# A change to a kernel

A Trainium2 kernel in raw Bass. Each change is traced through the code before it is run; then its result is given, and at the end why.

## The inputs

From the reference program:

~~~python
kernel_name = 'mk_recurrent_d1_jaxref_r4_18acc3'
_drawn_inputs = setup_inputs
def setup_inputs(seed: int=0):
    np.random.seed(seed)
    _w = jnp.asarray
    def _L0_attn_setup():
        import jax, jax.numpy as jnp
        import numpy as np
        B, T, V, D = (4, 512, 512, 128)
        key = jax.random.key(seed)
        ks = jax.random.split(key, 8)
        x = jax.random.normal(ks[0], (B, T, V), dtype=jnp.float32)
        Wq = 0.02 * jax.random.normal(ks[1], (V, D), dtype=jnp.float32)
        Wk = 0.02 * jax.random.normal(ks[2], (3, V, D), dtype=jnp.float32)
        Wv = 0.02 * jax.random.normal(ks[3], (3, V, D), dtype=jnp.float32)
        Wo = 0.02 * jax.random.normal(ks[4], (D, V), dtype=jnp.float32)
        Wg = 0.02 * jax.random.normal(ks[5], (V, 3), dtype=jnp.float32)
        decay_logits = jnp.array([0.0, 3.0, 5.0], dtype=jnp.float32)
        out_scale = jnp.float32(0.1)
        return {'x': x, 'Wq': Wq, 'Wk': Wk, 'Wv': Wv, 'Wo': Wo, 'Wg': Wg, 'decay_logits': decay_logits, 'out_scale': out_scale}
    _L0_attn_in = _L0_attn_setup()
    def _L0_ffn_setup():
        import jax, jax.numpy as jnp
        import numpy as np
        HIDDEN = 512
        INTER = 1376
        LUT_SIZE = 16
        def _ghost_linear(x, idx, lut):
            w = lut[idx]
            return jnp.einsum('bsh,oh->bso', x, w)
        key = jax.random.key(seed)
        k_x, k_lut, k_g, k_u, k_d = jax.random.split(key, 5)
        x = jax.random.normal(k_x, (2, 1024, HIDDEN), dtype=jnp.float32)
        lut = jax.random.normal(k_lut, (LUT_SIZE,), dtype=jnp.float32) * 0.02
        gate_idx = jax.random.randint(k_g, (INTER, HIDDEN), 0, LUT_SIZE, dtype=jnp.int32)
        up_idx = jax.random.randint(k_u, (INTER, HIDDEN), 0, LUT_SIZE, dtype=jnp.int32)
        down_idx = jax.random.randint(k_d, (HIDDEN, INTER), 0, LUT_SIZE, dtype=jnp.int32)
        return {'x': x, 'lut': lut, 'gate_idx': gate_idx, 'up_idx': up_idx, 'down_idx': down_idx}
    _L0_ffn_in = _L0_ffn_setup()
    _d = {'L0_attn_x': _L0_attn_in['x'], 'L0_attn_Wq': _L0_attn_in['Wq'], 'L0_attn_Wk': _L0_attn_in['Wk'], 'L0_attn_Wv': _L0_attn_in['Wv'], 'L0_attn_Wo': _L0_attn_in['Wo'], 'L0_attn_Wg': _L0_attn_in['Wg'], 'L0_attn_decay_logits': _L0_attn_in['decay_logits'], 'L0_attn_out_scale': _L0_attn_in['out_scale'], 'L0_ffn_lut': _L0_ffn_in['lut'], 'L0_ffn_gate_idx': _L0_ffn_in['gate_idx'], 'L0_ffn_up_idx': _L0_ffn_in['up_idx'], 'L0_ffn_down_idx': _L0_ffn_in['down_idx']}
    _x0 = _d['L0_attn_x']
    _d['L0_attn_x'] = jax.random.normal(jax.random.fold_in(jax.random.key(seed), 1), (8, 1024, 512), dtype=_x0.dtype)
    del _x0
    return _d
def setup_inputs(seed=0):
    import zlib
    import numpy as np
    out = dict(_drawn_inputs(seed))
    spreads = {}
    factors = {}
    for name, (base, spread) in spreads.items():
        noise = np.random.default_rng([zlib.crc32(name.encode()), seed]).standard_normal(out[name].shape)
        drawn = base * np.exp(spread * noise) if base else spread * noise
        out[name] = jnp.asarray(drawn.astype(out[name].dtype))
    for name, factor in factors.items():
        out[name] = (out[name] * factor).astype(out[name].dtype)
    return out
~~~

## The kernel

This version passes the check below. Parts that the changes do not touch are left out, as marked.

~~~python
from contextlib import ExitStack
import concourse.bass as bass
from concourse import mybir
ALU = mybir.AluOpType
ACT = mybir.ActivationFunctionType
AX = mybir.AxisListType
F32 = mybir.dt.float32
F16 = mybir.dt.float16
I32 = mybir.dt.int32
P = 128
BANK = 512
GT = 4
GRP = GT * P
NLUT = 16
CG = 4
QR = P // CG
XP = 9
WP = 8
FP = 14
TP = 14
QP = -14
SP = -16
HP = -(5 + 2 * WP + XP)
def attention_ffn_kernel(nc, x, idx, lut, wq, wk, wv, wo, wg, decay_logits, out_scale, out):
    NTOK, V = x.shape
    D = wq.shape[1]
    NH = wk.shape[0]
    KC = V // P
    F = 1376
    FC = -(-F // P)
    FM = [min(P, F - m * P) for m in range(FC)]
    T = 1024
    NB = NTOK // T
    GPB = T // GRP
    assert GPB == 2 and KC == 4 and D == P and V == BANK and NH == 3
    NBLK = idx.shape[0]
    UNR = 3
    SLOTS = 6
    HALF = GRP // 2
    HV = V // 2
    NSET = -(-FC // 2)
    NP = 7
    NPG = NSET * NP
    MS = [[m for m in (2 * s, 2 * s + 1) if m < FC] for s in range(NSET)]
    MW = [P * len(ms) for ms in MS]
    A11, S2, S1, S3, A12, S4, A22 = range(NP)
    A21 = NP
    T1, T2, T3, T4 = range(4)
    OP = [-QP, -QP, -QP - SP, XP]
    W_DOWN = 2 * KC * F
    assert NBLK * BANK >= W_DOWN + FC * V
    QKV = (1 + 2 * NH) * D + NH
    CK, CV, CGT = D, (1 + NH) * D, (1 + 2 * NH) * D
    HD = NH * D
    VB = [2, 3, 0, 1]
    TILES = [0, 2, 1, 3]
    DOWN = [3, 2, 1, 0]
    whole = W_DOWN // BANK + 1
    NDIR = 5
    UNITS = [("down", b) for b in range(whole, whole + NDIR)]
    SETS = [5, 2, 3, 4, 1, 0]
    BASE = {}
    for s in SETS:
        if s == NSET - 1:
            BASE[s] = len(UNITS) - 1
            UNITS += [("last", 1), ("last", 0)]
        else:
            BASE[s] = len(UNITS)
            UNITS += [("quad", s, A21), ("quad", s, A22), ("quad", s, A11), ("quad", s, A12)]
            UNITS.append(("down", whole + NDIR + SETS.index(s) - 1))
    UNITS.append(("ends",))
    NU = len(UNITS)
    EARLY = {s: n // 2 for n, s in enumerate(SETS)}
    def spans(c, col, w):
        found = []
        while w:
            n = min(w, BANK - col % BANK)
            found.append((c, col // BANK, col % BANK, n))
            c, col, w = c + n, col + n, w - n
        return found
    COLUMNS = {"ends": [(NU - 1, 0, W_DOWN, 2 * P), (NU - 1, 2 * P, (whole + 10) * BANK, 2 * P)]}
    COLUMNS[NSET - 1] = [(UNITS.index(("last", up)), k * P, (up * KC + k) * F + 2 * P * (NSET - 1), P)
                         for up in (1, 0) for k in range(KC)]
    for s in range(NSET - 1):
        COLUMNS[s] = [(UNITS.index(("quad", s, op)), k * 2 * P, (up * KC + k0 + k) * F + 2 * P * s, 2 * P)
                      for op, up, k0 in ((A21, 1, 0), (A22, 1, 2), (A11, 0, 0), (A12, 0, 2)) for k in range(2)]
    NCAST = {key: sum(len(spans(*cols[1:])) for cols in columns) for key, columns in COLUMNS.items()}
    SUM = {S1: (A21, 1, A22), S3: (A11, -1, A21), S2: (S1, -1, A11), S4: (S2, -1, A12)}
    SUMT = {T1: ("B12", -1, "B11"), T3: ("B22", -1, "B12"), T2: (T1, -1, "B22"), T4: (T2, 1, "B21")}
    CHAINED = (S2, S4)
    CHAINEDT = (T2, T4)
    PIECES = {}
    for s in SETS:
        for op, a, b in ((S4, 6, 7), (S1, 2, 3), (S3, 3, 4), (S2, 4, 5)):
            PIECES.setdefault(BASE[s] + a, []).append((s, op, 0))
            PIECES.setdefault(BASE[s] + b, []).append((s, op, 1))
    for op, u in ((T1, 23), (T2, 25), (T4, 27), (T3, 29)):
        PIECES.setdefault(u, []).append((None, op, 0))
        PIECES.setdefault(u + 1, []).append((None, op, 1))
    for j, u in enumerate((15, 17, 19, 21)):
        PIECES.setdefault(u, []).append(("x", j, 0))
        PIECES.setdefault(u + 1, []).append(("x", j, 1))
    PIECES.setdefault(14, []).append(("fade", 0, 0))
    PIECES.setdefault(22, []).append(("squares", 0, 0))
    for p in PIECES.values():
        p.sort(key=lambda piece: -piece[2])
    LATE = 2
    ORDERED = [piece for u in range(NU + LATE) for piece in PIECES.get(u, ())]
    NTH = {piece: n for n, piece in enumerate(ORDERED)}
    def bank_of(s, op):
        if s in (None, "x", "fade", "squares"):
            return 3
        return 2 if op == S3 else SETS.index(s) % 2
    BUSY = {}
    before = {}
    for n, (s, op, part) in enumerate(ORDERED):
        BUSY[s, op, part] = before.get(bank_of(s, op), 0)
        before[bank_of(s, op)] = n + 1
    STORED, HELD = [], {}
    n = 0
    for u in UNITS:
        if u[0] == "last":
            n += 4
            for op in ((A11, A12), (A21, A22))[u[1]]:
                HELD[NSET - 1, op] = n
        else:
            n += 4 if u[0] == "ends" else 2
            if u[0] == "quad":
                HELD[u[1], u[2]] = n
        STORED.append(n)
    LAG = 3
    WRITES = {}
    for s in SETS:
        for op, u in ((A22, 1), (A11, 2), (A12, 3), (S1, 3), (S3, 4), (S2, 5), (S4, 7)):
            WRITES.setdefault(BASE[s] + u + SLOTS + LAG, []).append((s, op))
    with ExitStack() as ctx:
        def sb(name, shape, dt):
            return ctx.enter_context(nc.sbuf_tensor(name, shape, dt))
        def ps(name, dt=F32):
            return ctx.enter_context(nc.psum_tensor(name, [P, BANK], dt))
        def sem(name):
            return ctx.enter_context(nc.semaphore(name))
        wd_hi = sb("wd_hi", [P, FC * V], F16)
        wd_lo = sb("wd_lo", [P, FC * V], F16)
        a_hi = sb("a_hi", [P, KC, QKV], F16)
        a_lo = sb("a_lo", [P, KC, QKV], F16)
        wo_hi = sb("wo_hi", [P, V], F16)
        wo_lo = sb("wo_lo", [P, V], F16)
        ring = sb("ring", [P, 2, NP, 2, BANK], F16)
        x_sb = sb("x_sb", [P, 2, GT, V], F32)
        xp = sb("xp", [P, 2, V], F32)
        xhat_half = sb("xhat_half", [P, GT, 2, V], F16)
        xt = sb("xt", [P, 2, 2 * KC, GRP], F16)
        xt_hi, xt_lo = xt[:, :, 0:KC], xt[:, :, KC:2 * KC]
        tt = sb("tt", [P, 4, HV], F32)
        chalf = sb("chalf", [P, 2, 2, 4 * HV], F16)
        xtc = sb("xtc", [P, 16, HALF], F16)
        q32 = sb("q32", [P, GRP], F32)
        state = sb("state", [P, HD], F32)
        faded = sb("faded", [P, HD], F32)
        mixed = sb("mixed", [P, D], F32)
        mixed_half = sb("mixed_half", [P, 2, 2, D], F16)
        plus = sb("plus", [P, P], F16)
        minus = sb("minus", [P, P], F16)
        mask = sb("mask", [P, NH, P], F32)
        flip = mixed
        fade_row = faded[:, :].rearrange("p (h t) -> p h t", h=NH)
        ones = mixed
        fade_rows = nc.dram_tensor("fade_rows", [P, NH, 2 * P], F32, kind="Internal")
        fade_s = sb("fade_s", [P, NH], F32)
        codes16 = nc.dram_tensor("codes16", [NU, QR, CG * BANK], F16, kind="Internal")
        blocks = nc.dram_tensor("blocks", [NSET, NP, P, 2, BANK], F16, kind="Internal")
        fade_t = sb("fade_t", [P, NH], F32)
        fade_tile = sb("fade_tile", [P, NH], F32)
        decay = sb("decay", [P, NH], F32)
        dlog = sb("dlog", [P, NH], F32)
        oscale = sb("oscale", [P, 1], F32)
        fade_q = sb("fade_q", [P, NH], F32)
        fade_v = sb("fade_v", [P, NH], F32)
        nhalf = sb("nhalf", [P, GT], F32)
        WO, LUT = 4, 5
        amax = sb("amax", [P, 6], F32)
        gsum = sb("gsum", [P, 5], F32)
        ebits = sb("ebits", [P, 6], I32)
        up_e = sb("up_e", [P, 6], I32)
        down_e = sb("down_e", [P, 6], I32)
        hf_e = sb("hf_e", [P, 2], I32)
        scale_up = sb("scale_up", [P, 6], I32)
        scale_down = sb("scale_down", [P, 6], I32)
        scale_hf = sb("scale_hf", [P, 2], I32)
        row_max = sb("row_max", [P, 1], F32)
        row_e = sb("row_e", [P, 1], I32)
        row_up = sb("row_up", [P, 1], I32)
        row_down = sb("row_down", [P, 1], I32)
        row_out = sb("row_out", [P, GT], F32)
        stats = sb("stats", [P, GT, 6], F32)
        moments = sb("moments", [P, GT, 2], F32)
        var = sb("var", [P, GT], F32)
        rstd = sb("rstd", [P, GT], F32)
        logit = sb("logit", [P, GT, NH], F32)
        lmax = sb("lmax", [P, GT], F32)
        lsub = sb("lsub", [P, GT, NH], F32)
        lexp = sb("lexp", [P, GT, NH], F32)
        lsum = sb("lsum", [P, GT], F32)
        lrs = sb("lrs", [P, GT], F32)
        gate = sb("gate", [P, GT, NH], F32)
        gate_t = sb("gate_t", [P, GT, NH], F32)
        lutrow = sb("lutrow", [P, NLUT], F32)
        lutcol = sb("lutcol", [P, CG], F32)
        quad = sb("quad", [P, CG], F32)
        lutpick = sb("lutpick", [P, CG, CG], F32)
        lut_sc = sb("lut_sc", [P, CG], F32)
        lut_hi = sb("lut_hi", [P, CG], F16)
        lut_hi32 = sb("lut_hi32", [P, CG], F32)
        lut_lo32 = sb("lut_lo32", [P, CG], F32)
        pidx = sb("pidx", [P, 1], I32)
# ... lines 217 to 222 left out
        HB = FC * GRP * 2
# ... lines 224 to 232 left out
        def halves(k, **dims):
            return at[k].bitcast(F16).rearrange("p (s j c) -> p s j c", s=2, **dims)
# ... lines 235 to 240 left out
        XC, YC, ZC, SC = (cb[:, 0], cb[:, 1]), cb[:, 2], cb[:, 3], cb[:, 4]
# ... lines 242 to 255 left out
        for half in (xt[:, 1].rearrange("p k t -> p (k t)"), chalf[:, :, :, :].rearrange("p a s v -> p (a s v)")):
            codes += [half[:, n:n + CG * BANK].rearrange("p (q c) -> p q c", q=CG) for n in (0, CG * BANK)]
        assert len(codes) == SLOTS
        def landed(b):
            return 16 * (b // SLOTS + (b % SLOTS >= NDIR))
        FB = [ps("F1"), ps("F2"), ps("F3"), ps("F4")]
        B = [ps("B0"), ps("B1"), ps("B2"), ps("B3")]
        LUHI = [FB[0], FB[1]]
        LULO = [FB[2], FB[3]]
        s_x = [sem("x_in0"), sem("x_in1")]
        s_y = [sem(f"y_out{t}") for t in range(GT)]
        s_first = [sem(f"first_codes{u}") for u in range(NDIR)]
        s_idx = [sem(f"codes_in{u}") for u in range(SLOTS)]
        s_cast_down = [sem(f"down_codes_cast{n}") for n in range(NSET - 1)]
        s_cast_set = {s: sem(f"set_codes_cast{s}") for s in SETS}
        s_cast_ends = sem("end_codes_cast")
        s_w = sem("qkv_in")
# ... lines 273 to 293 left out
        s_psum = sem("sum_in_psum")
        s_sum = sem("sum_stored")
# ... lines 296 to 301 left out
        s_xh = sem("xhat_ready")
        s_xhi = sem("xhat_hi_ready")
        s_xlo = sem("xhat_lo_ready")
        s_xt = [sem(f"xt_in{t}") for t in range(GT)]
        s_tt = sem("x_sums_ready")
        s_th = sem("x_sums_hi_ready")
        s_tl = sem("x_sums_lo_ready")
        s_xtc = sem("x_sums_in")
        s_pqk = sem("qk_in_psum")
        s_q32 = sem("q_ready")
        s_qk = sem("qk_hi_ready")
        s_qkl = sem("qk_lo_ready")
        s_pv = sem("v_in_psum")
        s_v = sem("v_hi_ready")
        s_vl = sem("v_lo_ready")
        s_lg = sem("logits_ready")
        s_vb = sem("vb_ready")
        s_vbh = sem("vb_hi_ready")
        s_vbl = sem("vb_lo_ready")
        s_sm = sem("softmax_step")
        s_exp = sem("exp_ready")
        s_kn = sem("k_nat_in")
        s_psc = sem("scores_in_psum")
        s_pr = sem("probs_ready")
        s_prh = sem("probs_hi_ready")
        s_prl = sem("probs_lo_ready")
        s_pat = sem("retrieved_in_psum")
        s_mix = sem("gated_ready")
        s_rs = sem("row_scale_step")
        s_pu = sem("update_in_psum")
        s_fade = sem("state_faded")
        s_st = sem("state_ready")
        s_bl = [sem(f"blend_in{t}") for t in range(GT)]
        s_go = sem("transposes_let_go")
        s_pp = sem("product_in_psum")
        s_e1 = sem("first_copied")
        s_u2 = sem("u2_ready")
        s_u4 = sem("u4_ready")
        s_c22 = sem("c22_ready")
        s_c12 = sem("c12_ready")
        s_c21 = sem("c21_ready")
        s_sg1 = sem("silu1_ready")
        s_sg2 = sem("silu2_ready")
        s_h1 = sem("h1_ready")
        s_h2 = sem("h2_ready")
        s_hh1 = sem("h1_hi_ready")
        s_hh2 = sem("h2_hi_ready")
        s_hl1 = sem("h1_lo_ready")
        s_hl2 = sem("h2_lo_ready")
        s_pf = sem("ffn_in_psum")
        s_pso = sem("attn_in_psum")
        s_g = sem("g_ready")
        s_y1 = sem("product_ready")
        s_yr = sem("y_ready")
        x_v = x.rearrange("(n t p) v -> n p t v", t=GT, p=P)
        out_v = out.rearrange("(n t p) v -> n p t v", t=GT, p=P)
        f_up = scale_up[:, :].bitcast(F32)
        f_down = scale_down[:, :].bitcast(F32)
        f_hf = scale_hf[:, :].bitcast(F32)
        SCORES = {2: 0, 12: 1, 24: 2, 34: 3}
        RETRIEVE = {6: 0, 17: 1, 29: 2}
        PROBS = {3: 0, 13: 1, 25: 2}
        LOWPR = {4: 0, 14: 1, 26: 2}
        MIX = {11: 0, 18: 1, 32: 2}
        UPDATE = {9: 0, 18: 1, 30: 2}
        ROWS1 = {16: 0, 24: 1}
        ROWS2 = {17: 0, 25: 1}
        BLEND = {20: 0, 28: 1}
        EXP, GATES = 0, 4
        XHAT = {10: 0, 12: 1, 26: 2, 27: 3}
        XLOW = {11: 0, 13: 1, 27: 2, 28: 3}
        XPOSE = {15: 0, 17: 1, 31: 2, 32: 3}
        XSUM = {16: 0, 29: 1}
        XSUMHI = {20: 0, 33: 1}
        XSUMLO = {22: 0}
        PARTS = ((0, CK), (CK, CV), (CV, CGT), (CGT, QKV))
        NSM = 6
        NMIX = 2 * NH
        NRS = 8
        NTT = 4
        MATS = [0, 1, 2, 3, WO]
        SQUARE_AT = {17: 0, 18: 1, 19: 2, 20: 3, 21: WO}
        HIGH_AT = {25: 0, 26: 1, 27: 2, 28: 3, 29: WO}
        LOW_AT = {29: 0, 30: 1, 31: 2, 32: 3, 33: WO}
        SCALES_AT = 26
        NORM_AT = 8
        XHAT_AT = {13: 0, 14: 1, 16: 2, 17: 3}
        XLOW_AT = {14: 0, 15: 1, 17: 2, 18: 3}
        X_AT = 7
        WEIGHTS_AT = {12: 0, 13: 1, 14: 2, 15: 3}
        FREE = 1
        def row_group(i, g):
            return i * GPB + (GPB - 1 - g)
        def width(s):
            return 2 * MW[s]
        def held(s, op, hl):
            if s is not None:
                return (a21 if op == A21 else ring[:, s % 2, op])[:, hl, 0:width(s)]
            if op in SUMT:
                return xtc[:, 8 * hl + 2 * op:8 * hl + 2 * op + 2, :]
            k, c = 2 * (op[1] == "2"), HALF * (op[2] == "2")
            return xt[:, 0, KC * hl + k:KC * hl + k + 2, c:c + HALF]
        block = ctx.enter_context(nc.Block())
        @block.sync
        def _(sp):
            for t in range(GT):
                sp.sem_inc(s_y[t], 16 * FREE)
            for par in range(2):
                for p in range(NP):
                    sp.sem_inc(s_ring[par][p], 16 * FREE)
            sp.sem_inc(s_xtc, 32 * FREE)
            for t in range(GT):
                sp.sem_inc(s_xt[t], 16 * FREE)
            sp.dma_start(lutrow[:, :], lut.partition_broadcast(P)).then_inc(s_small, 16)
            sp.dma_start(dlog[:, :], decay_logits.partition_broadcast(P)).then_inc(s_par, 16)
            sp.dma_start(oscale[:, :], out_scale.partition_broadcast(P)).then_inc(s_par, 16)
            def load_x(par, rows):
                for t in DOWN:
                    sp.dma_start(x_sb[:, par, t], x_v[rows][:, t]).then_inc(s_x[par], 16)
            def load_weights(n):
                if n == 0:
                    sp.dma_start(a32[:, :, 0:D], wq.rearrange("(c p) d -> p c d", p=P)).then_inc(s_w, 16)
                    sp.dma_start(a32[:, :, CGT:QKV], wg.rearrange("(c p) d -> p c d", p=P)).then_inc(s_w, 16)
                    sp.dma_start(wo32[:, :], wo).then_inc(s_wo, 16)
                else:
                    h = n - 1
                    sp.dma_start(a32[:, :, CK + h * D:CK + (h + 1) * D],
                                 wk[h].rearrange("(c p) d -> p c d", p=P)).then_inc(s_w, 16)
                    sp.dma_start(a32[:, :, CV + h * D:CV + (h + 1) * D],
                                 wv[h].rearrange("(c p) d -> p c d", p=P)).then_inc(s_w, 16)
            def transpose(dst, src, done):
                sp.sem_inc(s_go, 1)
                sp.dma_start_transpose(dst, src).then_inc(done, 16)
            def transpose_x(par, j, n):
                t = TILES[j]
                sp.wait_ge(s_xlo, n)
                transpose(xt[:, par, :, t * P:(t + 1) * P], xhat_half[:, t].rearrange("p s v -> p (s v)"), s_xt[t])
            def load_codes(b):
                u = UNITS[b]
                if u[0] == "down":
                    sp.wait_ge(s_cast_down[u[1] - whole - NDIR], 16)
                elif u[0] == "ends":
                    sp.wait_ge(s_cast_ends, 16 * NCAST["ends"])
                else:
                    s = u[1] if u[0] == "quad" else NSET - 1
                    sp.wait_ge(s_cast_set[s], 16 * NCAST[s])
                if b >= SLOTS:
                    sp.wait_ge(s_oh, CG * (b - SLOTS + 1))
                rows = codes16[b].unsqueeze(1).broadcast_to([QR, CG, CG * BANK])
                sp.dma_start(codes[b % SLOTS].rearrange("p q c -> p (q c)"), rows).then_inc(s_idx[b % SLOTS], 16)
            def write_block(s, op):
                if (s, op) in HELD:
                    sp.wait_ge(s_wst, HELD[s, op])
                else:
                    sp.wait_ge(s_sum, NTH[s, op, 1] + 1)
                w = width(s)
                sp.dma_start(blocks[s, op][:, :, 0:w], ring[:, s % 2, op, :, 0:w]).then_inc(s_wr[s % 2][op], 16)
            for b in range(NDIR, NU + SLOTS + LAG + LATE + 1):
                if b < NU:
                    load_codes(b)
                if b == X_AT:
                    load_x(0, row_group(0, 0))
                if b in WEIGHTS_AT:
                    load_weights(WEIGHTS_AT[b])
                for s, op in WRITES.get(b, ()):
                    write_block(s, op)
            sp.wait_ge(s_oh, CG * NU)
            def load_block(s, op):
                w = width(s)
                sp.dma_start(ring[:, s % 2, op, :, 0:w], blocks[s, op][:, :, 0:w]).then_inc(s_ring[s % 2][op], 16)
            def group(i, g, last):
                gi = i * GPB + g
                if not last:
                    nxt = row_group(i + (g + 1) // GPB, (g + 1) % GPB)
                    for t in DOWN:
                        sp.wait_ge(s_y[t], 16 * (gi + FREE))
                        sp.sem_inc(s_go, 1)
                        sp.dma_start(x_sb[:, 1 - g, t], x_v[nxt][:, t]).then_inc(s_x[1 - g], 16)
                sp.wait_ge(s_qkl, gi * (1 + NH) + 1 + NH)
                for s, half in enumerate((qk_hi, qk_lo)):
                    transpose(k_nat[:, s], half[:, 1:].rearrange("p j t -> p (j t)"), s_kn)
                def blend(n):
                    t = DOWN[n]
                    sp.wait_ge(s_rs, (gi * GT + n + 2) * NRS)
                    transpose(blend_t[:, t], mixed_half[:, n % 2].rearrange("p s d -> p (s d)"), s_bl[t])
                for n in range(NPG):
                    s, op = n // NP, n % NP
                    if s + 2 < NSET or not last:
                        sp.wait_ge(s_pp, gi * NPG + n + 1)
                        load_block((s + 2) % NSET, op)
                    if n in XPOSE and not last:
                        transpose_x(1 - g, XPOSE[n], gi * GT + GT + XPOSE[n] + 1)
                    if n in BLEND:
                        blend(BLEND[n])
                if not last:
                    for pair in range(2):
                        sp.wait_ge(s_tl, gi * 2 + pair + 1)
                        transpose(xtc[:, :, pair * P:(pair + 1) * P], chalf[:, pair].rearrange("p s v -> p (s v)"),
                                  s_xtc)
                for d, t in enumerate(DOWN):
                    if d < 2:
                        blend(GT - 2 + d)
                    sp.wait_ge(s_yr, gi * GT + d + 1 + FREE)
                    sp.sem_inc(s_go, 1)
                    sp.dma_start(out_v[row_group(i, g)][:, t], x_sb[:, g, t]).then_inc(s_y[t], 16)
            for par in range(2):
                for p in range(NP):
                    sp.wait_ge(s_wr[par][p], 16 * NSET // 2)
            with sp.Fori(0, NB - 1) as i:
                for g in range(GPB):
                    group(i, g, False)
            for g in range(GPB):
                group(NB - 1, g, g == GPB - 1)
            for t in range(GT):
                sp.wait_ge(s_y[t], 16 * (NB * GPB + FREE))
        @block.gpsimd
        def _(pool):
            G_ = nc.gpsimd
            pool.sem_inc(s_hl1, 2 * FREE)
            pool.sem_inc(s_hl2, 2 * FREE)
            pool.sem_inc(s_tt, 2 * NTT * FREE)
            def load_direct(b):
                rows = idx[UNITS[b][1]].rearrange("p q c -> p (q c)").unsqueeze(1).broadcast_to([QR, CG, CG * BANK])
                pool.dma_start(codes[b].rearrange("p q c -> p (q c)"), rows).then_inc(s_first[b], 16)
            for b in range(UNR):
                load_direct(b)
            def cast(u, c, col, w, done):
                for c, b, at0, n in spans(c, col, w):
                    pool.dma_start(codes16[u].rearrange("r (q c) -> (r q) c", q=CG)[:, c:c + n],
                                   idx[b].rearrange("r q c -> (r q) c")[:, at0:at0 + n]).then_inc(done, 16)
            def cast_down(n):
                b = whole + NDIR + n
                pool.dma_start(codes16[UNITS.index(("down", b))],
                               idx[b].rearrange("p q c -> p (q c)")).then_inc(s_cast_down[n], 16)
            G_.iota(pidx[:, :], pattern=[[0, 1]], base=0, channel_multiplier=1).then_inc(s_const, 1)
            G_.memset(eye4, 0.0).then_inc(s_cstep, 1)
            G_.memset(nhalf[:, :], -0.5).then_inc(s_cstep, 1)
            G_.memset(plus[:, :], 0.0).then_inc(s_cstep, 1)
            G_.memset(minus[:, :], 0.0).then_inc(s_cstep, 1)
# ... lines 541 to 549 left out
            def cast_set(s):
                for u, c, col, w in COLUMNS[s]:
                    cast(u, c, col, w, s_cast_set[s])
            for b in range(UNR, NDIR):
                load_direct(b)
            cast_set(SETS[0])
            for n in range(1, NSET):
                cast_set(SETS[n])
                cast_down(n - 1)
            for u, c, col, w in COLUMNS["ends"]:
# ... lines 560 to 580 left out
            def heads(ap):
                return ap.rearrange("p (h c) -> p h c", h=NH)
# ... lines 583 to 587 left out
                def low1(s):
                    c, M, w = gi * NSET + s + 1, FM[MS[s][0]], len(MS[s])
                    ms = slice(2 * s, 2 * s + w)
                    pool.wait_ge(s_hh1, c)
                    G_.tensor_tensor(h_lo[0:M, ms, 0:HALF], XC[s % 2][0:M, 0:w], h_hi[0:M, ms, 0:HALF],
                                     ALU.subtract).then_inc(s_hl1, 1)
                def low2(s):
                    c, M, w = gi * NSET + s + 1, FM[MS[s][0]], len(MS[s])
                    ms = slice(2 * s, 2 * s + w)
                    pool.wait_ge(s_hh2, c)
                    G_.tensor_tensor(h_lo[0:M, ms, HALF:GRP], SC[0:M, 0:w], h_hi[0:M, ms, HALF:GRP],
                                     ALU.subtract).then_inc(s_hl2, 1)
                def low_probs(n):
                    pool.wait_ge(s_prh, gi * GT + n + 1)
                    G_.tensor_tensor(pr_half[:, 1], probs[:, :], pr_half[:, 0], ALU.subtract).then_inc(s_prl, 1)
                    if n == GT - 1 and g == GPB - 1:
                        return
                    pool.wait_ge(s_prl, gi * GT + n + 1)
                    pool.wait_ge(s_st, gi * GT + n + 1)
                    G_.tensor_tensor(heads(faded[:, :]), heads(state[:, :]),
                                     fade_tile[:, :].unsqueeze(2).broadcast_to([P, NH, P]), ALU.mult).then_inc(s_fade, 1)
                def x_low(j):
                    t = TILES[j]
                    pool.wait_ge(s_xhi, gi * GT + GT + j + 1)
                    G_.tensor_tensor(xhat_half[:, t, 1], xp[:, j % 2], xhat_half[:, t, 0],
                                     ALU.subtract).then_inc(s_xlo, 1)
                def x_sums(pair):
                    c0 = (gi * 2 + 2 + pair) * NTT
                    b11, b21 = xp[:, 0, 0:HV], xp[:, 0, HV:V]
                    b12, b22 = xp[:, 1, 0:HV], xp[:, 1, HV:V]
                    pool.wait_ge(s_xh, gi * GT + GT + 2 * pair + 2)
                    G_.tensor_tensor(tt[:, T1], b12, b11, ALU.subtract).then_inc(s_tt, 1)
                    G_.tensor_tensor(tt[:, T3], b22, b12, ALU.subtract).then_inc(s_tt, 1)
                    pool.wait_ge(s_tt, c0 + 1)
                    G_.tensor_tensor(tt[:, T2], tt[:, T1], b22, ALU.subtract).then_inc(s_tt, 1)
                    pool.wait_ge(s_tt, c0 + 3)
                    G_.tensor_tensor(tt[:, T4], b21, tt[:, T2], ALU.add).then_inc(s_tt, 1)
                def x_sums_low(pair):
                    pool.wait_ge(s_th, gi * 2 + pair + 1)
                    G_.tensor_tensor(chalf[:, pair, 1], tt[:, :, :].rearrange("p c v -> p (c v)"), chalf[:, pair, 0],
                                     ALU.subtract).then_inc(s_tl, 1)
# ... lines 629 to 653 left out
        def _(act):
            act.sem_inc(s_g, FREE)
            def copy(dst, src, **kw):
                return nc.scalar.activation(dst, src, ACT.Copy, **kw)
            act.wait_ge(s_par, 32)
            nc.scalar.activation(decay[:, :], dlog[:, :], ACT.Exp, scale=-1.0).then_inc(s_dec, 1)
            def x_high(j, n):
                act.wait_ge(s_xh, n)
                copy(xhat_half[:, TILES[j], 0], xp[:, j % 2]).then_inc(s_xhi, 1)
            def square(n):
                if n == 0:
                    act.wait_ge(s_w, 16 * (2 + 2 * NH))
                if n == WO:
                    act.wait_ge(s_wo, 16)
                    src, dst = wo32[:, :], wo_hi[:, :]
                else:
                    src, dst = a32[:, :, slice(*PARTS[n])], a_hi[:, :, slice(*PARTS[n])]
                nc.scalar.activation(dst, src, ACT.Square, accum_out=amax[:, n:n + 1]).then_inc(s_sq, 1)
            def high(n):
                if n == 0:
                    act.wait_ge(s_scale, 2)
                if n == WO:
                    src, dst = wo32[:, :], wo_hi[:, :]
                else:
                    src, dst = a32[:, :, slice(*PARTS[n])], a_hi[:, :, slice(*PARTS[n])]
                copy(dst, src, scale=f_up[:, n:n + 1]).then_inc(s_ahi, 1)
            def store(b):
# ... lines 681 to 690 left out
                else:
# ... lines 692 to 694 left out
                    for n, op in enumerate(ops):
                        if op == A21:
                            if s != SETS[0]:
                                prev = SETS[SETS.index(s) - 1]
                                act.wait_ge(s_psum, NTH[prev, S3, 0] + 1)
                        elif EARLY[s]:
# ... lines 701 to 703 left out
            def store_sum(s, op, part):
                act.wait_ge(s_psum, NTH[s, op, part] + 1)
                bank = B[bank_of(s, op)]
                if s == "fade":
                    copy(faded[:, :], bank[:, 0:HD], scale=2.0 ** SP).then_inc(s_sum, 1)
                elif s == "squares":
                    copy(gsum[:, :], bank[:, 0:5]).then_inc(s_sum, 1)
                elif s == "x":
# ... lines 712 to 716 left out
                else:
                    if part == 0 and EARLY[s]:
                        act.wait_ge(s_wr[s % 2][op], 16 * EARLY[s])
                    copy(held(s, op, part), bank[:, 0:width(s)]).then_inc(s_sum, 1)
            for b in range(NU + LATE):
                if b < NU:
                    store(b)
                if b in XHAT_AT:
                    x_high(XHAT_AT[b], XHAT_AT[b] + 1)
                for piece in PIECES.get(b, ()):
                    store_sum(*piece)
                if b in SQUARE_AT:
                    square(SQUARE_AT[b])
                if b in HIGH_AT:
                    high(HIGH_AT[b])
            def group(i, g, last):
                gi = i * GPB + g
# ... lines 734 to 744 left out
                def pair(bank, s):
                    M, w = FM[MS[s][0]], len(MS[s])
                    return FB[bank][:, :].rearrange("p (m t) -> p m t", m=2)[0:M, 0:w]
                def first_copy(s):
                    q, M, w = gi * NSET + s, FM[MS[s][0]], len(MS[s])
                    act.wait_ge(s_pp, gi * NPG + s * NP + 1)
                    act.wait_ge(s_hl1, q - 1 + 2 * FREE)
                    copy(XC[s % 2][0:M, 0:w], pair(0, s)).then_inc(s_e1, 1)
                def silu1(s):
                    q, M, w = gi * NSET + s, FM[MS[s][0]], len(MS[s])
                    act.wait_ge(s_pp, gi * NPG + s * NP + 5)
                    act.wait_ge(s_hl2, q + 2 * FREE)
                    nc.scalar.activation(SC[0:M, 0:w], pair(0, s), ACT.Silu,
                                         scale=f_down[0:M, LUT:LUT + 1]).then_inc(s_sg1, 1)
                def silu2(s):
                    q, M, w = gi * NSET + s, FM[MS[s][0]], len(MS[s])
                    act.wait_ge(s_c12, q + 1)
                    nc.scalar.activation(YC[0:M, 0:w], YC[0:M, 0:w], ACT.Silu,
                                         scale=f_down[0:M, LUT:LUT + 1]).then_inc(s_sg2, 1)
                def high1(s):
                    q, M, w = gi * NSET + s, FM[MS[s][0]], len(MS[s])
                    act.wait_ge(s_h1, q + 1)
                    copy(h_hi[0:M, 2 * s:2 * s + w, 0:HALF], XC[s % 2][0:M, 0:w]).then_inc(s_hh1, 1)
                def high2(s):
                    q, M, w = gi * NSET + s, FM[MS[s][0]], len(MS[s])
                    act.wait_ge(s_h2, q + 1)
                    copy(h_hi[0:M, 2 * s:2 * s + w, HALF:GRP], SC[0:M, 0:w]).then_inc(s_hh2, 1)
                def high_probs(n):
                    act.wait_ge(s_pr, gi * GT + n + 1)
                    copy(pr_half[:, 0], probs[:, :]).then_inc(s_prh, 1)
# ... lines 775 to 811 left out
        def _(dve):
            V_ = nc.vector
# ... lines 814 to 818 left out
            def step(ins):
                init[0] += 1
                ins.then_inc(s_init, 1)
                dve.wait_ge(s_init, init[0])
            def norm(par, loads, gi):
                def aggregate(t):
                    V_.bn_aggr(moments[:, t], stats[:, t]).then_inc(s_mv, 1)
                def variance(a, b):
                    V_.tensor_scalar(var[:, a:b], moments[:, a:b, 1], 1e-5, 2.0 ** (-2 * XP), ALU.add,
                                     ALU.mult).then_inc(s_var, 1)
# ... lines 829 to 843 left out
            def xhat_tile(par, gi, j):
                t = TILES[j]
                if j == 0:
                    dve.wait_ge(s_rstd, gi + 1)
                V_.tensor_scalar(xp[:, j % 2], x_sb[:, par, t], moments[:, t, 0:1], rstd[:, t:t + 1],
                                 ALU.subtract, ALU.mult).then_inc(s_xh, 1)
            def x_low(j, n):
                dve.wait_ge(s_xhi, n)
                V_.tensor_tensor(xhat_half[:, TILES[j], 1], xp[:, j % 2], xhat_half[:, TILES[j], 0],
                                 ALU.subtract).then_inc(s_xlo, 1)
            def compare(b):
                u = b % UNR
                if b < NDIR:
                    dve.wait_ge(s_first[b], 16)
                else:
                    dve.wait_ge(s_idx[b % SLOTS], landed(b))
                if b >= UNR:
                    dve.wait_ge(s_lu, b - UNR + 1)
                for j in range(CG):
                    V_.tensor_scalar(onehot[:, u, j], codes[b % SLOTS], code[:, j:j + 1], None,
                                     ALU.is_equal).then_inc(s_oh, 1)
            def low_part(n, order):
                dve.wait_ge(s_ahi, order + 1)
                if n == WO:
                    src, dst, hi = wo32[:, :], wo_lo[:, :], wo_hi[:, :]
                else:
                    cut = slice(*PARTS[n])
                    src, dst, hi = a32[:, :, cut], a_lo[:, :, cut], a_hi[:, :, cut]
                V_.scalar_tensor_tensor(out=dst, in0=src, scalar=f_up[:, n:n + 1], in1=hi, op0=ALU.mult,
                                        op1=ALU.subtract).then_inc(s_alo, 1)
# ... lines 874 to 880 left out
            def exponents(src, cols, lo, hi):
                step(V_.tensor_scalar(ebits[:, cols], src.bitcast(I32), 23, None, ALU.logical_shift_right))
                if cols.start == 0:
                    step(V_.tensor_scalar(ebits[:, cols], ebits[:, cols], 127, None, ALU.add))
                    step(V_.tensor_scalar(ebits[:, cols], ebits[:, cols], 1, None, ALU.logical_shift_right))
                step(V_.tensor_scalar(ebits[:, cols], ebits[:, cols], lo, hi, ALU.max, ALU.min))
                up = FP if cols.start == 0 else WP
                step(V_.tensor_scalar(up_e[:, cols], ebits[:, cols], -1.0, 254.0 + up, ALU.mult, ALU.add))
            def down_exponents(cols, up):
                step(V_.tensor_scalar(down_e[:, cols], ebits[:, cols], float(-up - XP), None, ALU.add))
            def shifted(dst, src, done):
                V_.tensor_scalar(dst, src, 23, None, ALU.logical_shift_left).then_inc(done, 1)
# ... lines 893 to 907 left out
            for j in range(CG):
                V_.tensor_scalar(pick_hi[:, j], eye[:, :], lut_hi32[:, j:j + 1], None, ALU.mult).then_inc(s_pick, 1)
                V_.tensor_scalar(pick_lo[:, j], eye[:, :], lut_lo32[:, j:j + 1], None, ALU.mult).then_inc(s_pick, 1)
            for b in range(NU + 1):
                if b < NU:
                    compare(b)
                if b == 0:
# ... lines 915 to 931 left out
                if b in XHAT_AT:
# ... lines 933 to 935 left out
                    xhat_tile(0, 0, j)
                if b == SCALES_AT:
                    dve.wait_ge(s_sum, NTH["squares", 0, 0] + 1)
                    exponents(gsum[:, :], slice(0, LUT), 40.0, 200.0)
                    shifted(scale_up[:, 0:LUT], up_e[:, 0:LUT], s_scale)
                    down_exponents(slice(0, LUT), FP)
                    shifted(scale_down[:, 0:LUT], down_e[:, 0:LUT], s_scale)
                if b in LOW_AT:
                    low_part(LOW_AT[b], MATS.index(LOW_AT[b]))
            dve.wait_ge(s_lscale, 3)
            dve.wait_ge(s_par, 32)
            for m, n in enumerate((0, 1, 2, WO)):
                V_.tensor_scalar(oscale[:, :], oscale[:, :], f_down[:, n:n + 1], 2.0 ** OP[m], ALU.mult,
                                 ALU.mult).then_inc(s_osc, 1)
# ... lines 950 to 954 left out
            def heads(ap):
                return ap.rearrange("p (h c) -> p h c", h=NH)
            def spread(col):
                return col[:, :].unsqueeze(2).broadcast_to([P, NH, P])
            wide = lambda ap: ap[:, :].unsqueeze(2).broadcast_to([P, GT, NH])
            def softmax_in(gi):
                n0 = gi * NSM
                dve.wait_ge(s_lg, gi * GT + GT)
                V_.tensor_reduce(lmax[:, :], logit[:, :, :], AX.X, ALU.max).then_inc(s_sm, 1)
                dve.wait_ge(s_sm, n0 + 1)
                V_.tensor_tensor(lsub[:, :, :], logit[:, :, :], wide(lmax), ALU.subtract).then_inc(s_sm, 1)
            def softmax_out(gi):
                n0 = gi * NSM
                dve.wait_ge(s_exp, gi + 1)
                V_.tensor_reduce(lsum[:, :], lexp[:, :, :], AX.X, ALU.add).then_inc(s_sm, 1)
                dve.wait_ge(s_sm, n0 + 3)
                V_.reciprocal(lrs[:, :], lsum[:, :]).then_inc(s_sm, 1)
                dve.wait_ge(s_sm, n0 + 4)
                V_.tensor_tensor(gate[:, :, :], lexp[:, :, :], wide(lrs), ALU.mult).then_inc(s_sm, 1)
                dve.wait_ge(s_sm, n0 + 5)
                V_.tensor_tensor(gate_t[:, :, :], gate[:, :, :],
                                 fade_q[:, :].unsqueeze(1).broadcast_to([P, GT, NH]), ALU.mult).then_inc(s_sm, 1)
# ... lines 977 to 1024 left out
            def probs_masked(gi, n):
                dve.wait_ge(s_mask, 16)
                dve.wait_ge(s_psc, gi * GT + n + 1)
                dve.wait_ge(s_st, gi * GT + n + 1)
                V_.tensor_tensor(probs[:, :], B[1][:, 0:HD], mask[:, :, :].rearrange("p h c -> p (h c)"),
                                 ALU.mult).then_inc(s_pr, 1)
            def update_state(i, g, n):
                if n == GT - 1 and g == GPB - 1:
                    dve.wait_ge(s_pat, (i * GPB + g) * GT + n + 1)
                    V_.memset(state[:, :], 0.0).then_inc(s_st, 1)
                    return
                k = i * (GPB * GT - 1) + g * GT + n
                dve.wait_ge(s_fade, k + 1)
                dve.wait_ge(s_pu, k + 1)
                V_.tensor_tensor(state[:, :], B[0][:, 0:HD], faded[:, :], ALU.add).then_inc(s_st, 1)
# ... lines 1040 to 1063 left out
                def pair(bank, s):
                    M, w = FM[MS[s][0]], len(MS[s])
                    return FB[bank][:, :].rearrange("p (m t) -> p m t", m=2)[0:M, 0:w]
                def u2(s):
                    q, M, w = gi * NSET + s, FM[MS[s][0]], len(MS[s])
                    xc = XC[s % 2][0:M, 0:w]
                    dve.wait_ge(s_e1, q + 1)
                    dve.wait_ge(s_pp, gi * NPG + s * NP + 2)
                    V_.tensor_tensor(xc, xc, pair(1, s), ALU.subtract).then_inc(s_u2, 1)
                def u4(s):
                    q, M, w = gi * NSET + s, FM[MS[s][0]], len(MS[s])
                    dve.wait_ge(s_u2, q + 1)
                    if s:
                        dve.wait_ge(s_h2, q)
                    else:
                        dve.wait_ge(s_yr, gi * GT + FREE)
                    dve.wait_ge(s_pp, gi * NPG + s * NP + 3)
                    V_.tensor_tensor(YC[0:M, 0:w], pair(3, s), XC[s % 2][0:M, 0:w], ALU.add).then_inc(s_u4, 1)
                def c22(s):
                    q, M, w = gi * NSET + s, FM[MS[s][0]], len(MS[s])
                    dve.wait_ge(s_u4, q + 1)
                    dve.wait_ge(s_pp, gi * NPG + s * NP + 4)
                    V_.tensor_tensor(ZC[0:M, 0:w], pair(2, s), YC[0:M, 0:w], ALU.add).then_inc(s_c22, 1)
                def c12(s):
                    q, M, w = gi * NSET + s, FM[MS[s][0]], len(MS[s])
                    dve.wait_ge(s_c22, q + 1)
                    dve.wait_ge(s_pp, gi * NPG + s * NP + 6)
                    V_.tensor_tensor(YC[0:M, 0:w], YC[0:M, 0:w], pair(3, s), ALU.subtract).then_inc(s_c12, 1)
                def c21(s):
                    q, M, w = gi * NSET + s, FM[MS[s][0]], len(MS[s])
                    xc = XC[s % 2][0:M, 0:w]
                    dve.wait_ge(s_pp, gi * NPG + s * NP + 7)
                    V_.tensor_tensor(xc, pair(2, s), xc, ALU.add).then_inc(s_c21, 1)
                def h1(s):
                    q, M, w = gi * NSET + s, FM[MS[s][0]], len(MS[s])
                    xc = XC[s % 2][0:M, 0:w]
                    dve.wait_ge(s_c21, q + 1)
                    dve.wait_ge(s_sg1, q + 1)
                    V_.scalar_tensor_tensor(out=xc, in0=SC[0:M, 0:w], scalar=f_hf[0:M, 0:1], in1=xc, op0=ALU.mult,
                                            op1=ALU.mult).then_inc(s_h1, 1)
                def h2(s):
                    q, M, w = gi * NSET + s, FM[MS[s][0]], len(MS[s])
                    dve.wait_ge(s_h1, q + 1)
                    dve.wait_ge(s_sg2, q + 1)
                    V_.scalar_tensor_tensor(out=SC[0:M, 0:w], in0=YC[0:M, 0:w], scalar=f_hf[0:M, 0:1],
                                            in1=ZC[0:M, 0:w], op0=ALU.mult, op1=ALU.mult).then_inc(s_h2, 1)
# ... lines 1110 to 1168 left out
        def _(pe):
            T_ = nc.tensor
            def look_up(b):
                if b >= 2:
                    pe.wait_ge(s_wst, STORED[b - 2])
                u = b % UNR
                for j in range(CG):
                    pe.wait_ge(s_oh, b * CG + j + 1)
                    for pick, bank in ((pick_hi, LUHI[b % 2]), (pick_lo, LULO[b % 2])):
                        for q in range(CG):
                            ins = T_.matmul(bank[QR * q:QR * (q + 1), :], pick[:, j], onehot[:, u, j, q],
                                            start=(j == 0), stop=(j == CG - 1))
                ins.then_inc(s_lu, 1)
            def ready(s, op):
                if s is None and op not in SUMT:
                    pe.wait_ge(s_sum, NTH["x", GT - 1, 1] + 1)
                elif (s, op) in HELD:
                    pe.wait_ge(s_wst, HELD[s, op])
                else:
                    pe.wait_ge(s_sum, NTH[s, op, 1] + 1)
# ... lines 1189 to 1204 left out
            def take_high(s, op):
                bank = B[bank_of(s, op)][:, :] if s is None else B[bank_of(s, op)][:, 0:width(s)]
                pe.wait_ge(s_sum, NTH[s, op, 0] + 1)
                T_.matmul(bank, minus[:, :], held(s, op, 0), start=False, stop=True,
                          skip_group_check=True).then_inc(s_psum, 1)
            def turn_fade():
                if BUSY["fade", 0, 0]:
                    pe.wait_ge(s_sum, BUSY["fade", 0, 0])
                pe.wait_ge(s_const, 3)
                pe.wait_ge(s_pow, 1)
                for h in range(NH):
                    ins = T_.matmul(B[3][:, h * P:(h + 1) * P], fade_s[:, h:h + 1].broadcast_to([P, P]), flip[:, :],
                                    start=True, stop=True, skip_group_check=True)
                ins.then_inc(s_psum, 1)
            def add_squares():
                if BUSY["squares", 0, 0]:
                    pe.wait_ge(s_sum, BUSY["squares", 0, 0])
                pe.wait_ge(s_const, 4)
                pe.wait_ge(s_sq, 5)
                T_.matmul(B[3][:, 0:5], ones[:, :], amax[:, 0:5], start=True, stop=True,
                          skip_group_check=True).then_inc(s_psum, 1)
            def turn_x(j, hl):
                bank = B[bank_of("x", j)]
                if BUSY["x", j, hl]:
                    pe.wait_ge(s_sum, BUSY["x", j, hl])
                pe.wait_ge(s_xlo, j + 1)
                for k in range(KC):
                    ins = T_.matmul(bank[:, k * P:(k + 1) * P], xhat_half[:, TILES[j], hl, k * P:(k + 1) * P],
                                    plus[:, :], start=True, stop=True, skip_group_check=True)
                ins.then_inc(s_psum, 1)
            pe.wait_ge(s_pick, 2 * CG)
            pe.wait_ge(s_eye, 2)
            for b in range(NU + LATE):
                if b < NU:
                    look_up(b)
                for s, op, part in PIECES.get(b, ()):
                    if s == "fade":
                        turn_fade()
                    elif s == "squares":
                        add_squares()
                    elif s == "x":
# ... lines 1246 to 1250 left out
            def three(bank, pairs, cols, M=P):
                n = 0
                for k, (sh, sl, mh, ml) in enumerate(pairs):
                    for a, b in ((sh, mh), (sh, ml), (sl, mh)):
                        ins = T_.matmul(bank[0:M, 0:cols], a, b, start=(n == 0), stop=(n == 3 * len(pairs) - 1))
                        n += 1
                return ins
            def sum3(out, ah, al, bh, bl):
                T_.matmul(out, ah, bh, start=True, stop=False)
                T_.matmul(out, ah, bl, start=False, stop=False)
                return T_.matmul(out, al, bh, start=False, stop=True)
            def scores(gi, g, n):
                t = DOWN[n]
                cols = slice(t * P, (t + 1) * P)
                if n == 0:
                    for done in (s_lg, s_vl, s_vbl):
                        pe.wait_ge(done, gi * GT + GT)
                else:
                    pe.wait_ge(s_pr, gi * GT + n)
                for h in range(NH):
                    ins = sum3(B[1][:, h * D:(h + 1) * D], qk_hi[:, 1 + h, cols], qk_lo[:, 1 + h, cols],
                               qk_hi[:, 0, cols], qk_lo[:, 0, cols])
                ins.then_inc(s_psc, 1)
# ... lines 1274 to 1296 left out
            def group(i, g, last):
# ... lines 1298 to 1318 left out
                def product(s, p):
# ... lines 1320 to 1346 left out
                    for n, m in enumerate(MS[s]):
                        M = FM[m]
# ... lines 1349 to 1366 left out
                for d, t in enumerate(DOWN):
# ... lines 1368 to 1376 left out
                    for k in range(FC):
                        K = FM[k]
# ... lines 1379 to 1403 left out
def kernel(**inputs):
# ... lines 1405 to 1408 left out
    B, T, V = a["attn_x"].shape
    F = a["ffn_gate_idx"].shape[0]
# ... lines 1411 to 1413 left out
    parts = [w.T.reshape(V // 128, 128, F).transpose(1, 0, 2).reshape(128, -1)
             for w in (a["ffn_gate_idx"], a["ffn_up_idx"])]
    parts.append(down.reshape(chunks, 128, V).transpose(1, 0, 2).reshape(128, -1))
    cols = sum(p.shape[1] for p in parts)
    blocks = -(-cols // 512)
# ... lines 1419 to 1429 left out
    args = [nc.dram_tensor(f"in_{k}", v.shape, mybir.dt.from_np(v.dtype), kind="ExternalInput").ap()
            for k, v in arrays.items()]
    out = nc.dram_tensor("out_y", (B * T, V), F32, kind="ExternalOutput").ap()
# ... lines 1433 to 1436 left out
~~~

## The check

Each version is built for the chip and then run in the instruction-level simulator with its race detector on. The run must end, and the outputs must be finite and agree with the reference within bounds. A version can fail by a data race, a semaphore race, a deadlock, NaN or inf, wrong values, a read of memory that it has not written, or a refusal by the build. The simulator fills memory that was never written with NaN and refuses most reads of bytes that still belong to an earlier tile.

## Change 1, to the kernel above

~~~diff
--- before.py
+++ after.py
@@ -101,7 +101,7 @@
         PIECES.setdefault(u, []).append(("x", j, 0))
         PIECES.setdefault(u + 1, []).append(("x", j, 1))
     PIECES.setdefault(14, []).append(("fade", 0, 0))
-    PIECES.setdefault(22, []).append(("squares", 0, 0))
+    PIECES.setdefault(23, []).append(("squares", 0, 0))
     for p in PIECES.values():
         p.sort(key=lambda piece: -piece[2])
     LATE = 2
@@ -128,11 +128,12 @@
             if u[0] == "quad":
                 HELD[u[1], u[2]] = n
         STORED.append(n)
-    LAG = 3
+    LAG = {SETS[0]: 0, SETS[1]: 1}
+    FARTHEST = 3
     WRITES = {}
     for s in SETS:
         for op, u in ((A22, 1), (A11, 2), (A12, 3), (S1, 3), (S3, 4), (S2, 5), (S4, 7)):
-            WRITES.setdefault(BASE[s] + u + SLOTS + LAG, []).append((s, op))
+            WRITES.setdefault(BASE[s] + u + SLOTS + LAG.get(s, FARTHEST), []).append((s, op))
     with ExitStack() as ctx:
         def sb(name, shape, dt):
             return ctx.enter_context(nc.sbuf_tensor(name, shape, dt))
@@ -380,15 +381,15 @@
         NRS = 8
         NTT = 4
         MATS = [0, 1, 2, 3, WO]
-        SQUARE_AT = {17: 0, 18: 1, 19: 2, 20: 3, 21: WO}
-        HIGH_AT = {25: 0, 26: 1, 27: 2, 28: 3, 29: WO}
-        LOW_AT = {29: 0, 30: 1, 31: 2, 32: 3, 33: WO}
-        SCALES_AT = 26
+        SQUARE_AT = {18: 0, 19: 1, 20: 2, 21: 3, 22: WO}
+        HIGH_AT = {26: 0, 27: 1, 28: 2, 29: 3, 30: WO}
+        LOW_AT = {30: 0, 31: 1, 32: 2, 33: 3, 34: WO}
+        SCALES_AT = 27
         NORM_AT = 8
         XHAT_AT = {13: 0, 14: 1, 16: 2, 17: 3}
         XLOW_AT = {14: 0, 15: 1, 17: 2, 18: 3}
         X_AT = 7
-        WEIGHTS_AT = {12: 0, 13: 1, 14: 2, 15: 3}
+        WEIGHTS_AT = {14: 0, 15: 1, 16: 2, 17: 3}
         FREE = 1
         def row_group(i, g):
             return i * GPB + (GPB - 1 - g)
@@ -456,7 +457,7 @@
                     sp.wait_ge(s_sum, NTH[s, op, 1] + 1)
                 w = width(s)
                 sp.dma_start(blocks[s, op][:, :, 0:w], ring[:, s % 2, op, :, 0:w]).then_inc(s_wr[s % 2][op], 16)
-            for b in range(NDIR, NU + SLOTS + LAG + LATE + 1):
+            for b in range(NDIR, NU + SLOTS + FARTHEST + LATE + 1):
                 if b < NU:
                     load_codes(b)
                 if b == X_AT:
~~~

### Trace

1. The hunks, in order.
- `PIECES.setdefault(23, ...)("squares", 0, 0)`: the squares piece moves from unit 22 to unit 23. It uses PSUM bank `B[3]`, semaphores `s_psum` and `s_sum`, and the tables `ORDERED`, `NTH`, `BUSY`.
- `LAG` becomes a dictionary with `FARTHEST = 3`. It alters the `sp` step at which ring blocks of sets 5 and 2 are written to `blocks`, signalled on `s_wr`.
- `SQUARE_AT`, `HIGH_AT`, `LOW_AT`, `SCALES_AT` all move by +1. They touch `a32`, `a_hi`, `a_lo`, `wo_hi`, `wo_lo`, `amax`, `s_sq`, `s_ahi`, `s_alo`, `s_scale`.
- `WEIGHTS_AT` moves by +2, to steps 14..17. It touches `a32`, `wo32`, `s_w`, `s_wo`.
- The `sp` loop bound uses `FARTHEST`, so its length is unchanged.

2. The units. `FC` = 11, `NSET` = 6, `W_DOWN` = 11008, `whole` = 22. Five down units are 0..4, `BASE[5]` = 4, and the two last units are 5 and 6. Then `BASE[2]` = 7, `BASE[3]` = 12, `BASE[4]` = 17, `BASE[1]` = 22, `BASE[0]` = 27, and "ends" is 32. `NU` = 5 + 2 + 25 + 1 = 33.

3. Who shares unit 23? The set loop appends `(4, S4, 0)` there, since 17 + 6 = 23. The next loop, `(T1, 23)`, appends `(None, T1, 0)`. The squares piece is appended last. The sort key is `-piece[2]`, the sort is stable, and all three have part 0, so the order is S4 part 0, T1 part 0, squares. Unit 24 holds `(4, S4, 1)`, `(None, T1, 1)`, `(1, S1, 0)`. Calling the index of `(4, S4, 0)` n, T1 part 0 is n+1, squares n+2, S4 part 1 n+3, T1 part 1 n+4.

4. Which bank do these use? `bank_of` returns 3 for `None` and for "squares". So squares now lies between T1 part 0 and T1 part 1 in `B[3]`. Before the change it stood in unit 22 after `("x", 3, 1)`, with T1 not yet begun. T1 part 0 leaves an fp32 sum in `B[3]`; ACT copies the high half. Part 1 needs the same sum still standing: `take_high` runs `T_.matmul(bank, minus[:, :], held(s, op, 0), start=False, ...)`. The dispatch lines are left out, but `take_high` is the printed routine that completes a sum's low part, with `s is None` handled explicitly.

5. Does squares spoil the sum? It waits `BUSY["squares", 0, 0]` = n+2, so T1's high copy is done, then issues `T_.matmul(B[3][:, 0:5], ones, amax[:, 0:5], start=True, ...)`. The Trainium skill's PSUM page says a first matmul clears the written bits of the whole 2 KiB bank on the quadrants it writes, and a later matmul without the flag overwrites where the bit is clear. So T1 part 1 writes minus the high half in columns 5..511 and adds it to the squares totals in columns 0..4. T1's low half in `xtc` is wrong, by values as large as the high half.

6. Is the ACT read of squares ordered before T1 part 1 writes the bank? ACT waits `s_psum` >= n+3 and runs `copy(gsum[:, :], bank[:, 0:5])`, raising `s_sum` to n+3. On PE, after squares come `look_up(24)`, S4 part 1 and T1 part 1.
- `look_up(24)` waits `s_wst >= STORED[22]`, an ACT store from its step 22, earlier than the squares copy.
- S4 part 1 waits `s_sum` >= `NTH[4, S4, 0] + 1` = n+1.
- T1 part 1 waits `s_sum` >= `NTH[None, T1, 0] + 1` = n+2.
None requires n+3. `take_high` does not use `BUSY`.

7. Could another engine close it? `look_up(24)` needs `s_oh` from `compare(24)`, which waits `s_lu` >= 22 and its codes. `sp` loads codes 24 after `s_oh` >= 76 and after writes up to step 23, which concern set 5, set 2 and set 3's A blocks, all held before unit 23. No printed chain passes through ACT's squares copy. PE writes `B[3][:, 0:512]` while ACT may read `B[3][:, 0:5]`: an unordered read and write of the same PSUM bytes, same bank.

8. Do the earlier block writes overrun the ring? For set 5, A22 is written at 4 + 1 + 6 = 11 and S4 at 17; `write_block` waits on `s_wst` for held blocks and `s_sum` at `NTH[s, op, 1] + 1` for sums. S4 part 1 of set 5 is at unit 11, and codes through 17 are already issued. For set 2, S4 is at 7 + 7 + 7 = 21 against unit 14. The printed rewrite of a sum slot waits `s_wr[s % 2][op]` at 16·`EARLY[s]`; some waits in `store` are left out. Earlier writes only loosen these. The last write is 27 + 7 + 9 = 43, inside the range to 44 exclusive.

9. Weights and squares. `sp` loads at 14..17, and ACT's `square(0)` at 18 waits `s_w` for all of them but `wo`, for which `square(WO)` waits `s_wo`. Step 17 of `sp` needs `s_oh` for units up to 11 only. Squares at PE unit 23 waits `s_sq` >= 5, with the fifth at ACT step 22, before ACT's step 23 pieces. No cycle. DVE at 27 waits the squares store, while ACT's `high(0)` at 26 waits `s_scale` >= 2. `compare(27)` needs only `look_up(24)`, so it goes forward.

10. `LOW_AT` now ends with `34: WO`. The DVE loop is `for b in range(NU + 1)`, that is 0..33. At 33 it runs `low_part(3)`, and 34 never comes. So `low_part(WO)` is never issued, `wo_lo` has no printed writer left, and `s_alo` reaches four increments instead of five. ACT's loop reaches 34, so `high(WO)` at 30 is safe. The reader of `wo_lo` and the wait on `s_alo` are in left-out lines. A wait for five would hang; without one, `wo_lo` is unwritten memory. Either comes after the start-up units.

11. Ranking. Both faults are fixed by the schedule. The bank 3 interleaving comes at units 23 and 24, in start-up, with an unordered PE write against an ACT read and wrong T1 lows. The missing `low_part(WO)` bites later, as a hang or an unwritten read. The forecast is a data race on `B[3]` met first, with the hang next in likelihood should the detector not count it.

Verdict before the run: it fails with a data race (chance of passing: 2 in 100).

### Result

The version failed with a data race.

~~~text
PsumBankConflict: PSUM bank conflict (core 0): PE WRITE(B3) and the earlier Activation READ(B3) both use PSUM bank 7, partitions 0-31, and nothing orders them: the earlier instruction is Activation instruction #104 and engine PE is only synchronized with Activation instructions through #103.
Prior Instruction I-1786 : ACT Activation wait:S[sum_in_psum]>=42 out=[dt.float32@gsum_set:[[5, 128], [1, 5]]] in=[dt.float32@B3_set:[[512, 128], [1, 5]], 0, 1, 0] func=ActivationFunctionType.Copy  update:S[sum_stored]++1
Current Instruction I-5835 :  PE Matmult wait:S[sum_stored]>=41 out=[dt.float32@B3_set:[[512, 128], [1, 512]]] in=[dt.float16@xtc_set:[[4096, 128], [1, 512]], dt.float16@minus_set:[[128, 128], [1, 128]]] start_tensor_calc=False stop_tensor_calc=True tile_size=(128, 128) tile_position=(0, 0)  update:S[sum_in_psum]++1
~~~

## Trying a fix

Step 6 found this race: PE's T1 low-part matmul waits `sum_stored`>=41, while Activation's `gsum` copy waits `sum_in_psum`>=42 and raises `sum_stored` to 42. Squares must precede T1 in B3, as step 5 also needs. Step 10's unreachable `34: WO` needs mending too.

~~~diff
--- before.py
+++ after.py
@@ -95,4 +95,5 @@
             PIECES.setdefault(BASE[s] + a, []).append((s, op, 0))
             PIECES.setdefault(BASE[s] + b, []).append((s, op, 1))
+    PIECES.setdefault(23, []).append(("squares", 0, 0))
     for op, u in ((T1, 23), (T2, 25), (T4, 27), (T3, 29)):
         PIECES.setdefault(u, []).append((None, op, 0))
@@ -102,5 +103,4 @@
         PIECES.setdefault(u + 1, []).append(("x", j, 1))
     PIECES.setdefault(14, []).append(("fade", 0, 0))
-    PIECES.setdefault(23, []).append(("squares", 0, 0))
     for p in PIECES.values():
         p.sort(key=lambda piece: -piece[2])
@@ -384,5 +384,5 @@
         SQUARE_AT = {18: 0, 19: 1, 20: 2, 21: 3, 22: WO}
         HIGH_AT = {26: 0, 27: 1, 28: 2, 29: 3, 30: WO}
-        LOW_AT = {30: 0, 31: 1, 32: 2, 33: 3, 34: WO}
+        LOW_AT = {29: 0, 30: 1, 31: 2, 32: 3, 33: WO}
         SCALES_AT = 27
         NORM_AT = 8
~~~

Unit 23 now runs S4, squares, T1, so bank 3 keeps the passing version's order and the T1 pair is unbroken; T1's opening likely waits on `BUSY`. The fifth square, at ACT step 22, still precedes the squares piece. `LOW_AT` ends at 33, inside the DVE loop, and waits for `high(WO)` at ACT step 30 without a cycle. The remaining risk is a left-out line that ties the later weight loads or earlier block writes to the old steps. Chance of passing: 88 in 100.

The patched version passed the check.

The run confirms that the patched version passes, though it was not run on a chip. The patch cures the race and the missing `low_part(WO)`, but no run tested the `LOW_AT` hunk alone, and it gives up that table's shift. "Squares must precede T1" is too strong: the gap between T4 part 1 and T3 part 0 breaks no printed pair, if the scale tables move later. T1's opening wait is a guess at left-out lines.

## Why change 1 failed

The deciding rule, that two engines may not use one PSUM bank in the same 32-partition quadrant unordered, is in the message and in the Trainium skill's PSUM page. That page reports an error and wrong data where such accesses coincide, so a run on a chip could end with an error and a wrong `gsum`. Before the change, squares stood after `("x", 3, 1)` and ahead of T1, which protected `take_high`. The other rule is that a table key acts only within its loop's range.

The trace in hindsight. The forecast was right. Steps 3, 4 and 6 decided it. Step 8 is false in "inside the range to 44 exclusive": 33 + 6 + 3 + 2 + 1 = 45 exclusive, so the last step is 44, and the write at 43 still fits. Step 9's "needs only `look_up(24)`" leaves out the wait of `compare(27)` for the codes of unit 27; `sp` loads those after `s_oh` >= 88, so the conclusion stands. The first result settles the missing order, not step 5's wrong lows (not run). Step 10's missing `low_part(WO)` follows from `range(NU + 1)`; its hang or unwritten read rests on left-out lines and is not run. The patched version lacks that fault, with `33: WO`. Step 4 relied on left-out dispatch, which the failing matmul in the message confirms; step 8 left some waits in `store` open.

To carry over. When a one-off piece is moved in a schedule whose pieces share a PSUM bank, list that bank's pieces in issue order and check that no `start=True` matmul falls between the two parts of a sum, or between a sum and one chained onto it, while the sum must still stand in the bank. Check also that each new write of the bank waits for the last read, not only for its own first part. When step tables shift, compare each largest key with the range of the loop that reads it.
